# A change to a kernel

A Trainium2 kernel in Tile. Each change is traced through the code before it is run; then its result is given, and at the end why.

## The inputs

From the reference program:

~~~python
kernel_name = 'mk_prb_d1_jaxref_r2_e63069'
_drawn_inputs = setup_inputs
def setup_inputs(seed: int=0):
    np.random.seed(seed)
    _w = jnp.asarray
    def _L0_attn_setup():
        import jax, jax.numpy as jnp
        import numpy as np
        B, N, DM, H = (1, 1024, 512, 16)
        CURV = 1.0
        key = jax.random.key(seed)
        ks = jax.random.split(key, 5)
        s = 1.0 / np.sqrt(DM)
        x = jax.random.normal(ks[0], (B, N, DM), dtype=jnp.float32)
        Wq = jax.random.uniform(ks[1], (DM, DM), jnp.float32, -s, s)
        Wk = jax.random.uniform(ks[2], (DM, DM), jnp.float32, -s, s)
        Wv = jax.random.uniform(ks[3], (DM, DM), jnp.float32, -s, s)
        Wo = jax.random.uniform(ks[4], (DM, DM), jnp.float32, -s, s)
        return {'x': x, 'Wq': Wq, 'Wk': Wk, 'Wv': Wv, 'Wo': Wo}
    _L0_attn_in = _L0_attn_setup()
    def _L0_ffn_setup():
        import jax, jax.numpy as jnp
        import numpy as np
        INT4_QMAX = 7.0
        def simulate_quantize_int4(w):
            scale = jnp.max(jnp.abs(w)) / INT4_QMAX
            q = jnp.clip(jnp.round(w / scale), -8.0, 7.0)
            return q * scale
        key = jax.random.key(seed)
        k_x, k_w, k_bias, k_a, k_b = jax.random.split(key, 5)
        d_in, features, rank = (512, 512, 16)
        x = jax.random.normal(k_x, (4, 4096, d_in), dtype=jnp.float32)
        kernel = jax.random.normal(k_w, (d_in, features), dtype=jnp.float32)
        bias = jax.random.normal(k_bias, (features,), dtype=jnp.float32)
        a = jax.random.normal(k_a, (d_in, rank), dtype=jnp.float32) * (1.0 / np.sqrt(d_in))
        b = jax.random.normal(k_b, (rank, features), dtype=jnp.float32) * 0.01
        return {'x': x, 'kernel': kernel, 'bias': bias, 'a': a, 'b': b}
    _L0_ffn_in = _L0_ffn_setup()
    _d = {'L0_attn_x': _L0_attn_in['x'], 'L0_attn_Wq': _L0_attn_in['Wq'], 'L0_attn_Wk': _L0_attn_in['Wk'], 'L0_attn_Wv': _L0_attn_in['Wv'], 'L0_attn_Wo': _L0_attn_in['Wo'], 'L0_ffn_kernel': _L0_ffn_in['kernel'], 'L0_ffn_bias': _L0_ffn_in['bias'], 'L0_ffn_a': _L0_ffn_in['a'], 'L0_ffn_b': _L0_ffn_in['b']}
    _x0 = _d['L0_attn_x']
    _d['L0_attn_x'] = jax.random.normal(jax.random.fold_in(jax.random.key(seed), 1), (8, 1024, 512), dtype=_x0.dtype)
    del _x0
    return _d
def setup_inputs(seed=0):
    import zlib
    import numpy as np
    out = dict(_drawn_inputs(seed))
    spreads = {}
    factors = {'L0_attn_Wq': 8.0,
     'L0_attn_Wk': 8.0,
     'L0_attn_Wv': 8.0,
     'L0_attn_Wo': 8.0,
     'L0_ffn_a': 8.0,
     'L0_ffn_b': 8.0}
    for name, (base, spread) in spreads.items():
        noise = np.random.default_rng([zlib.crc32(name.encode()), seed]).standard_normal(out[name].shape)
        drawn = base * np.exp(spread * noise) if base else spread * noise
        out[name] = jnp.asarray(drawn.astype(out[name].dtype))
    for name, factor in factors.items():
        out[name] = (out[name] * factor).astype(out[name].dtype)
    return out
~~~

## The kernel

This version passes the check below.

~~~python
import concourse.bass as bass
import concourse.tile as tile
from collections import deque
from concourse import mybir
from concourse._compat import with_exitstack
from concourse.masks import make_identity
F32 = mybir.dt.float32
F32R = mybir.dt.float32r
AF = mybir.ActivationFunctionType
ALU = mybir.AluOpType
AX = mybir.AxisListType
P = 128
HD = 32
N = 1024
HALF = 512
KT = 8
D = 512
DC = 4
LN_EPS = 1e-5
ROUND = 12582912.0
SQRT_SET = 3
KR = 102
NORM_LEAST = 16.0
T_MM = 0.216
def r_(ap):
    return ap.bitcast(F32R)
class Fast:
    def __init__(self, ctx, tc, x, WqT, WkT, WvT, WoT, Wf, bias, laT, lb, out, least):
        self.tc, self.nc = tc, tc.nc
        self.x, self.out, self.least = x, out, least
        self.W = dict(q=WqT, k=WkT, v=WvT, o=WoT, f=Wf)
        self.bias, self.laT, self.lb = bias, laT, lb
        self.B = x.shape[0] // N
        self.const = ctx.enter_context(tc.tile_pool(name="const", bufs=1))
        self.pool = ctx.enter_context(tc.tile_pool(name="work", bufs=1))
        self.dram = ctx.enter_context(tc.tile_pool(name="dram", bufs=2, space=bass.MemoryType.DRAM))
        self.ps = ctx.enter_context(tc.tile_pool(name="ps", bufs=1, space=bass.MemoryType.PSUM))
        self.uid = 0
        self.events = {}
        self.now = -1000
        self.prologue = True
        self.flip = 0
    def t(self, shape, tag, bufs=1, pool=None):
        self.uid += 1
        return (pool or self.pool).tile(shape, F32, tag=tag, name=f"{tag}_{self.uid}", bufs=bufs)
    def m(self, shape):
        self.uid += 1
        tag = "m"
        if self.prologue:
            self.flip = (self.flip + 1) % 4
            if self.flip:
                return self.ps.tile([P, 2 * HALF], F32, tag="psc", name=f"mp_{self.uid}", bufs=3)[
                    : shape[0], : shape[1]
                ]
        return self.ps.tile(shape, F32, tag=tag, name=f"m_{self.uid}", bufs=1)
    def at(self, step, f, *args):
        assert step > self.now, (step, self.now)
        self.events.setdefault(step, []).append((f, args))
    def setup(self):
        nc = self.nc
        self.ident = self.const.tile([P, P], F32, tag="ident", name="ident")
        make_identity(nc, self.ident)
        self.head_sum = self.const.tile([P, HD], F32, tag="head_sum", name="head_sum")
        nc.gpsimd.memset(self.head_sum, 0.0)
        for h in range(4):
            nc.gpsimd.memset(self.head_sum[h * HD : (h + 1) * HD, h : h + 1], 1.0)
        self.ones = self.const.tile([P, P], F32, tag="ones", name="ones")
        nc.gpsimd.memset(self.ones, 1.0)
        def constant(value, name):
            c = self.const.tile([P, 1], F32, tag=name, name=name)
            nc.gpsimd.memset(c, value)
            return c
        self.b_zero = constant(0.0, "b_zero")
        self.b_one = constant(1.0, "b_one")
        self.b_m1 = constant(-1.0, "b_m1")
        self.b_eps = constant(LN_EPS, "b_eps")
        self.fg = self.const.tile([64, 4], F32, tag="fg", name="fg")
        for rows, values in ((slice(0, 32), (0.0, 2.0, 2.0, 0.0)), (slice(32, 64), (1.0, 0.0, 0.0, 1.0))):
            for i, v in enumerate(values):
                nc.gpsimd.memset(self.fg[rows, i : i + 1], v)
        self.norm_min = self.const.tile([64, P], F32, tag="norm_min", name="norm_min")
        nc.gpsimd.memset(self.norm_min, 3e38)
    def split_weight(self, which, scratch, layout):
        nc = self.nc
        w = self.t([P, DC, D], "opq", 2)
        hi = self.t([P, DC, D], "opk", 2)
        src = self.W[which].rearrange("(c p) o -> p c o", p=P)
        for c in range(DC):
            nc.scalar.dma_start(w[:, c, :], src[:, c, :])
        if which == "f":
            self.quantise(w)
        nc.scalar.activation(r_(hi), w, AF.Copy)
        nc.vector.tensor_tensor(r_(w), w, hi, ALU.subtract)
        for i, part in enumerate((hi, w)):
            layout(scratch, i, part)
    def quantise(self, wf):
        nc = self.nc
        flat = wf.rearrange("p c o -> p (c o)")
        most = self.t([P, 1], "q_most")
        least = self.t([P, 1], "q_least")
        nc.vector.tensor_reduce(most, flat, AX.X, ALU.max)
        nc.vector.tensor_reduce(least, flat, AX.X, ALU.min)
        nc.vector.scalar_tensor_tensor(most, least, -1.0, most, ALU.mult, ALU.max)
        row = self.m([1, P])
        nc.tensor.transpose(row, most, self.ident)
        one = self.t([1, 1], "q_one")
        nc.vector.tensor_reduce(one, row, AX.X, ALU.max)
        every = self.m([P, 1])
        nc.tensor.matmul(every, self.ones[0:1, :], one, start=True, stop=True)
        scale = self.t([P, 1], "q_scale")
        inv = self.t([P, 1], "q_inv")
        nc.vector.tensor_scalar(scale, every, 1.0 / 7.0, None, ALU.mult)
        nc.vector.reciprocal(inv, scale)
        nc.vector.tensor_scalar(flat, flat, inv, ROUND, ALU.mult, ALU.add)
        nc.vector.tensor_scalar(flat, flat, ROUND, -8.0, ALU.subtract, ALU.max)
        nc.vector.tensor_scalar(flat, flat, 7.0, None, ALU.min)
        la = self.t([16, D], "aT", 2)
        lb = self.t([16, D], "aT", 2)
        nc.scalar.dma_start(la, self.laT)
        nc.scalar.dma_start(lb, self.lb)
        for c in range(DC):
            ab = self.m([P, D])
            nc.tensor.matmul(ab, la[:, c * P : (c + 1) * P], lb, start=True, stop=True)
            nc.vector.scalar_tensor_tensor(wf[:, c, :], wf[:, c, :], scale, ab, ALU.mult, ALU.add)
    def weights_qk(self):
        nc, dram = self.nc, self.dram
        self.wqk_d = dram.tile([DC, P, 2, 2, DC, P], F32, tag="wqk_d", name="wqk_d", bufs=1)
        for i, which in enumerate("qk"):
            def layout(d, j, part, i=i):
                for g in range(DC):
                    nc.sync.dma_start(d[g, :, i, j, :, :], part[:, :, g * P : (g + 1) * P])
            self.split_weight(which, self.wqk_d, layout)
    def weights_v(self):
        nc, dram = self.nc, self.dram
        self.wv_d = dram.tile([2, P, 2, DC, 2 * P], F32, tag="wv_d", name="wv_d", bufs=1)
        def layout(d, j, part):
            for h in range(2):
                nc.sync.dma_start(d[h, :, j, :, :], part[:, :, h * 2 * P : (h + 1) * 2 * P])
        self.split_weight("v", self.wv_d, layout)
    def weights_big(self):
        nc, dram = self.nc, self.dram
        self.big_d = {}
        for which in "fo":
            self.big_d[which] = dram.tile([P, 2, DC, D], F32, tag=f"w{which}_d", name=f"w{which}_d", bufs=1)
            def layout(d, j, part):
                nc.sync.dma_start(d[:, j, :, :], part)
            self.split_weight(which, self.big_d[which], layout)
        self.bias2 = self.const.tile([2, D], F32, tag="bias2", name="bias2")
        b0 = self.t([1, D], "row", 6)
        b1 = self.t([1, D], "row", 6)
        nc.scalar.dma_start(b0, self.bias)
        nc.vector.tensor_copy(r_(b1), b0)
        nc.vector.tensor_tensor(r_(b0), b0, b1, ALU.subtract)
        nc.sync.dma_start(self.bias2[0:1, :], b1)
        nc.sync.dma_start(self.bias2[1:2, :], b0)
    def load_wqk(self, g):
        self.wqk = self.t([P, 2, 2, DC, P], "wqk")
        self.nc.sync.dma_start(self.wqk, self.wqk_d[g])
    def load_wv(self, h):
        self.wv = self.t([P, 2, DC, 2 * P], "wv")
        self.nc.sync.dma_start(self.wv, self.wv_d[h])
    def load_big(self, which):
        self.big = self.t([P, 2, DC, D], "big")
        self.nc.sync.dma_start(self.big, self.big_d[which])
    def passes(self, po, lhs, rhs, last=True):
        nc = self.nc
        n = 0
        for c in range(DC):
            for i, j in ((0, 0), (0, 1), (1, 0)):
                nc.tensor.matmul(po, r_(lhs(i, c)), r_(rhs(j, c)), start=(n == 0), stop=(last and n == 11))
                n += 1
                yield
    def ln_load(self, b, hf):
        self.xin = getattr(self, "xin", {})
        for j in range(4):
            xt = self.t([P, D], "row", 6)
            r0 = b * N + hf * HALF + j * P
            self.nc.sync.dma_start(xt, self.x[r0 : r0 + P, :])
            self.xin[b, hf * 4 + j] = xt
    def ln_stats(self, b, hf):
        nc = self.nc
        mv = self.t([P, 4, 2], "mv", 2)
        for j in range(4):
            stats = self.t([P, nc.vector.BN_STATS_DIM], "stats", 2)
            nc.vector.bn_stats(stats, self.xin[b, hf * 4 + j])
            nc.vector.bn_aggr(mv[:, j, :], stats)
        rs = self.t([P, 4], "rs", 2)
        ve = self.t([P, 4], "ve", 2)
        nt = self.t([P, 4], "nt_", 2)
        var = mv[:, :, 1]
        nc.vector.tensor_scalar(ve, var, LN_EPS, None, ALU.add)
        nc.scalar.activation(rs, ve, AF.Sqrt, bias=self.b_zero)
        nc.vector.reciprocal(rs, rs)
        nc.vector.tensor_tensor(nt, rs, rs, ALU.mult)
        nc.vector.tensor_tensor(nt, nt, ve, ALU.mult)
        nc.vector.tensor_scalar(nt, nt, -0.5, 1.5, ALU.mult, ALU.add)
        nc.vector.tensor_tensor(rs, rs, nt, ALU.mult)
        for j in range(4):
            xt = self.xin[b, hf * 4 + j]
            nc.gpsimd.tensor_scalar(xt, xt, mv[:, j, 0:1], rs[:, j : j + 1], ALU.subtract, ALU.mult)
    def ln_item(self, b, t):
        nc = self.nc
        if t == 0:
            self.xnT = self.t([P, 2, DC, N], "xnT")
        xnT = self.xnT
        xt = self.xin.pop((b, t))
        ptr = self.m([P, DC * P])
        for c in range(DC):
            nc.tensor.transpose(ptr[:, c * P : (c + 1) * P], xt[:, c * P : (c + 1) * P], self.ident)
            yield 0.11
        yield None
        src = ptr.rearrange("p (c j) -> p c j", c=DC)
        hi = xnT[:, 0, :, t * P : (t + 1) * P]
        lo = xnT[:, 1, :, t * P : (t + 1) * P]
        nc.scalar.copy(r_(hi), src)
        nc.vector.tensor_tensor(r_(lo), src, hi, ALU.subtract)
    def project_item(self, b, g, w, hf):
        nc = self.nc
        if w == 0 and hf == 0:
            self.raw = [self.t([P, N], f"raw{i}") for i in range(2)]
            self.n2 = self.t([64, N], "hi")
            self.sq = {}
        raw, wqk, xnT = self.raw, self.wqk, self.xnT
        pp = self.m([P, HALF])
        cols = slice(hf * HALF, (hf + 1) * HALF)
        for _ in self.passes(pp, lambda i, c: wqk[:, w, i, c, :], lambda i, c: xnT[:, i, c, cols]):
            yield T_MM
        if w == 1 and hf == 1:
            bg = b * DC + g + 1
            if bg < self.B * DC:
                self.load_wqk(bg % DC)
        yield None
        sq = self.t([P, HALF], "sq", 2)
        self.sq[w] = sq
        nc.scalar.activation(sq, pp, AF.Square, bias=self.b_zero)
        nc.vector.tensor_copy(raw[w][:, cols], pp)
    def square_sums_item(self, b, g, hf):
        nc = self.nc
        sq, n2 = self.sq, self.n2
        pn = self.m([64, HALF])
        for w in range(2):
            nc.tensor.matmul(pn[w * HD : (w + 1) * HD, :], self.head_sum, sq[w], start=True, stop=True)
            yield 0.46
        yield None
        nc.vector.tensor_copy(n2[:, hf * HALF : (hf + 1) * HALF], pn)
        if hf == 1:
            raw = self.raw
            n = self.now
            self.nt = self.t([64, P], "nt")
            for w in range(2):
                nc.sync.dma_start(
                    self.nt[w * 32 : (w + 1) * 32, :], n2[w * HD : w * HD + 4, :].rearrange("h (s j) -> h s j", j=P)
                )
            st = dict(raw=raw, nt=self.nt, bg=(b, g))
            self.at(n + 2, self.norms, st)
    def norms(self, st):
        nc = self.nc
        nt = st["nt"]
        nc.vector.tensor_tensor(self.norm_min, self.norm_min, nt, ALU.min)
        fg = self.fg
        r = self.t([64, P], "nr")
        xy = self.t([64, 2, P], "nxy")
        hi = self.t([64, 2, P], "nhi")
        lo = self.t([64, 2, P], "nlo")
        nc.vector.tensor_scalar(r, nt, 1.0, None, ALU.subtract)
        nc.vector.reciprocal(r, r)
        nc.vector.tensor_scalar(xy[:, 0, :], nt, fg[:, 1:2], fg[:, 0:1], ALU.mult, ALU.add)
        nc.vector.tensor_scalar(xy[:, 1, :], nt, fg[:, 3:4], fg[:, 2:3], ALU.mult, ALU.add)
        for i in range(2):
            nc.vector.tensor_tensor(xy[:, i, :], xy[:, i, :], r, ALU.mult)
        nb = self.dram.tile([2, 4, N], F32, tag="nb", name=f"nb_{self.now}", bufs=2)
        nd = self.dram.tile([2, 6, 4, N], F32, tag="nd", name=f"nd_{self.now}", bufs=2)
        for w in range(2):
            rows = slice(w * 32, (w + 1) * 32)
            nc.sync.dma_start(nb[w].rearrange("h (s j) -> (h s) j", j=P), xy[rows, 1 - w, :])
        nc.vector.tensor_copy(r_(hi), xy)
        nc.vector.tensor_tensor(r_(lo), xy, hi, ALU.subtract)
        for w, parts in ((0, (hi, lo, hi)), (1, (hi, hi, lo))):
            rows = slice(w * 32, (w + 1) * 32)
            for i, part in enumerate(parts):
                dst = nd[w, 2 * i : 2 * i + 2].rearrange("e h (s j) -> (h s) e j", j=P)
                nc.sync.dma_start(dst, part[rows, :, :])
        st["nd"] = nd
        st["nb"] = nb
        st["od"] = self.dram.tile([2, 2, P, N], F32, tag="od", name=f"od_{self.now}", bufs=2)
        n = self.now
        self.spread(st, 0)
        self.at(n + 3, self.scale, st, 0)
    def spread(self, st, w):
        bc = self.t([P, N], "hi")
        for h in range(4):
            self.nc.sync.dma_start(bc[h * HD : (h + 1) * HD, :], st["nb"][w, h].partition_broadcast(HD))
        st["bc"] = bc
    def scale(self, st, w):
        nc = self.nc
        raw = st["raw"][w]
        nc.vector.scalar_tensor_tensor(raw, raw, -2.0 if w == 0 else 1.0, st["bc"], ALU.mult, ALU.mult)
        hi = self.t([P, N], "hi")
        nc.scalar.copy(r_(hi), raw)
        nc.sync.dma_start(st["od"][w, 0], hi)
        n = self.now
        self.at(n + 1, self.scale_lo, st, w, hi)
    def scale_lo(self, st, w, hi):
        nc = self.nc
        raw = st["raw"][w]
        nc.vector.tensor_tensor(r_(raw), raw, hi, ALU.subtract)
        nc.sync.dma_start(st["od"][w, 1], raw)
        if w == 0:
            self.spread(st, 1)
            self.at(self.now + 2, self.scale, st, 1)
            return
        b, g = st["bg"]
        pr = (b * DC + g) * 2
        self.at(max(self.now + 1, pr * 16 - 15), self.operands, st, 0, pr)
        self.at(max(self.now + 2, pr * 16 + 1), self.operands, st, 1, pr + 1)
    def operands(self, st, i, pair):
        nc = self.nc
        ops = []
        for w, tag in ((0, "opq"), (1, "opk")):
            op = self.t([KR, 2, N], tag, 2)
            for j, part in enumerate((0, 0, 1) if w == 0 else (0, 1, 0)):
                src = st["od"][w, part, i * 64 : (i + 1) * 64, :].rearrange("(h d) n -> d h n", h=2)
                nc.sync.dma_start(op[j * HD : (j + 1) * HD, :, :], src)
            nc.sync.dma_start(op[96:KR, :, :], st["nd"][w, :, 2 * i : 2 * i + 2, :])
            ops.append(op)
        self.ops[pair] = ops
    def value_item(self, b, h, t):
        nc = self.nc
        if t == 0:
            self.v[b, h] = [self.t([P, KT, P], "v", 3) for _ in range(2)]
        v, xnT, wv = self.v[b, h], self.xnT, self.wv
        pv = self.m([P, 2 * P])
        toks = slice(t * P, (t + 1) * P)
        for _ in self.passes(pv, lambda i, c: xnT[:, i, c, toks], lambda i, c: wv[:, i, c, :]):
            yield T_MM / 2
        if t == KT - 1:
            self.load_wv(1 - h)
        yield None
        for k in range(2):
            nc.vector.tensor_copy(v[k][:, t, :], pv[:, k * P : (k + 1) * P])
    def value_sum_item(self, b, h):
        nc = self.nc
        v = self.v[b, h]
        vs = self.t([P, 2 * P], "vs")
        for k in range(2):
            part = vs[:, k * P : (k + 1) * P]
            nc.gpsimd.tensor_tensor(part, v[k][:, 0, :], v[k][:, 1, :], ALU.add)
            for t in range(2, KT):
                nc.gpsimd.tensor_tensor(part, part, v[k][:, t, :], ALU.add)
        yield 0.0
        yield None
        yield None
        yield None
        pv = self.m([P, 4])
        for i in range(4):
            for hf in range(2):
                nc.tensor.matmul(
                    pv[hf * 64 : (hf + 1) * 64, i : i + 1],
                    vs[:, i * 64 : (i + 1) * 64],
                    self.ones[:, 0:1],
                    start=True,
                    stop=True,
                )
                yield 0.16
        yield None
        sv = self.t([P, 4], "sv", 2)
        nc.vector.tensor_copy(sv, pv)
        self.sv[b, h] = sv
    def ffn_load(self, b, t):
        xr = self.t([P, D], "row", 6)
        r0 = b * N + t * P
        self.nc.sync.dma_start(xr, self.x[r0 : r0 + P, :])
        return xr
    def ffn_item(self, b, t):
        nc = self.nc
        if t == 0:
            self.park[b] = self.dram.tile([KT, P, D], F32, tag="park", name=f"park_{b}", bufs=2)
        xnT, big = self.xnT, self.big
        xr = self.ffn_load(b, t)
        po = self.m([P, D])
        toks = slice(t * P, (t + 1) * P)
        nc.tensor.matmul(po, r_(self.ones2), r_(self.bias2), start=True, stop=False)
        yield T_MM
        n = 0
        for c in range(DC):
            for i, j in ((0, 0), (0, 1), (1, 0)):
                nc.tensor.matmul(po, r_(xnT[:, i, c, toks]), r_(big[:, j, c, :]), start=False, stop=(n == 11))
                n += 1
                yield T_MM
        if t == KT - 1:
            self.load_big("o")
        yield None
        nc.vector.tensor_tensor(xr, po, xr, ALU.add)
        nc.sync.dma_start(self.park[b][t], xr)
    def out_load(self, b, t):
        nc = self.nc
        aT = self.t([P, 2, DC, P], "aT", 2)
        nc.sync.dma_start(aT, self.attn[b][t])
        pk = self.t([P, D], "row", 6)
        nc.sync.dma_start(pk, self.park[b][t])
        self.out_in[b, t] = (aT, pk)
    def out_item(self, b, t):
        nc = self.nc
        if (b, t) not in self.out_in:
            self.out_load(b, t)
        if t + 1 < KT:
            self.out_load(b, t + 1)
        aT, pk = self.out_in.pop((b, t))
        big = self.big
        po = self.m([P, D])
        for _ in self.passes(po, lambda i, c: aT[:, i, c, :], lambda i, c: big[:, i, c, :]):
            yield T_MM
        if t == KT - 1 and b + 1 < self.B:
            self.load_big("f")
        yield None
        nc.vector.tensor_tensor(pk, po, pk, ALU.add)
        r0 = b * N + t * P
        nc.sync.dma_start(self.out[r0 : r0 + P, :], pk)
    def scores(self, i):
        nc = self.nc
        pair, kt, hh = i // 16, (i % 16) // 2, i % 2
        opq, opk = self.ops[pair]
        psc = self.ps.tile([P, N], F32, tag="psc", name=f"psc_{i}", bufs=3)
        for hf in range(2):
            cols = slice(hf * HALF, (hf + 1) * HALF)
            nc.tensor.matmul(
                psc[:, cols], r_(opk[:, hh, kt * P : (kt + 1) * P]), r_(opq[:, hh, cols]), start=True, stop=True
            )
        self.psc[i] = psc
    def act1(self, i):
        nc = self.nc
        w = self.t([P, N], "w", 6)
        self.w[i] = w
        if self.by_square(i):
            nc.scalar.activation(w, self.psc[i], AF.Square, bias=self.b_one)
        else:
            nc.scalar.activation(w, self.psc[i], AF.Relu, bias=self.b_zero)
    @staticmethod
    def by_square(i):
        return i % 3 != 2
    def mid(self, i):
        nc = self.nc
        w = self.w[i]
        if self.by_square(i):
            nc.gpsimd.tensor_scalar(w, w, -1.0, 0.0, ALU.add, ALU.max)
        else:
            nc.vector.scalar_tensor_tensor(w, self.psc[i], 2.0, w, ALU.add, ALU.mult)
    def act2(self, i):
        self.nc.scalar.activation(self.w[i], self.w[i], AF.Sqrt, bias=self.b_zero)
    def weight(self, i):
        self.nc.vector.scalar_tensor_tensor(self.w[i], self.psc.pop(i), 0.0, self.w[i], ALU.max, ALU.subtract)
    def presum(self, i):
        pair, kt, hh = i // 16, (i % 16) // 2, i % 2
        if kt % 2 == 1:
            ws = self.t([P, N], "ws", 5)
            self.nc.gpsimd.tensor_tensor(ws, self.w[i - 2], self.w[i], ALU.add)
            self.ws[pair, kt // 2, hh] = ws
    def average(self, pair, kt):
        nc = self.nc
        b, g, pr = pair // 8, (pair % 8) // 2, pair % 2
        if kt == 0:
            self.pav[pair] = self.ps.tile([P, HALF], F32, tag="pav", name=f"pav_{pair}", bufs=1)
        pav = self.pav[pair]
        v = self.v[b, g // 2][g % 2]
        for hf in range(2):
            for hh in range(2):
                q = hf * 2 + hh
                c0 = pr * 64 + hh * HD
                nc.tensor.matmul(
                    pav[q * HD : (q + 1) * HD, :],
                    v[:, kt, c0 : c0 + HD],
                    self.w[pair * 16 + kt * 2 + hh][:, hf * HALF : (hf + 1) * HALF],
                    start=(kt == 0),
                    stop=(kt == KT - 1),
                )
        for hh in range(2):
            if kt % 2 == 1:
                self.w.pop(pair * 16 + kt * 2 + hh)
                self.w.pop(pair * 16 + kt * 2 - 2 + hh)
    def den_item(self, pair, part):
        nc = self.nc
        pd = self.m([P, HALF])
        for k in range(2):
            for hf in range(2):
                for hh in range(2):
                    q = hf * 2 + hh
                    ws = self.ws[pair, part * 2 + k, hh]
                    nc.tensor.matmul(
                        pd[q * HD : (q + 1) * HD, :],
                        self.ones[:, 0:HD],
                        ws[:, hf * HALF : (hf + 1) * HALF],
                        start=(k == 0),
                        stop=(k == 1),
                    )
                    yield 0.235
        yield None
        ds = self.t([P, HALF], "ds", 2)
        nc.scalar.copy(ds, pd)
        if part == 0:
            self.dc[pair] = self.t([P, 2, 16], "dc", 2)
        dc = self.dc[pair]
        for q in range(4):
            nc.sync.dma_start(
                dc[q * HD : (q + 1) * HD, part, :], ds[q * HD : q * HD + 1, :].rearrange("o (p j) -> o p j", j=16)
            )
        if part == 1:
            self.at(self.now + 2, self.inverse, pair)
    def inverse(self, pair):
        nc = self.nc
        dc = self.dc.pop(pair)
        rec = self.t([P, 16], "rec", 2)
        nc.vector.scalar_tensor_tensor(rec, dc[:, 0, :], float(N), dc[:, 1, :], ALU.add, ALU.add)
        nc.vector.reciprocal(rec, rec)
        rd = self.dram.tile([4, HALF], F32, tag="rd", name=f"rd_{pair}", bufs=2)
        nc.sync.dma_start(rd.rearrange("q (p j) -> (q p) j", j=16), rec)
        rb = self.t([P, HALF], "ds", 2)
        for q in range(4):
            nc.sync.dma_start(rb[q * HD : (q + 1) * HD, :], rd[q].partition_broadcast(HD))
        self.at(self.now + 3, self.normalise, pair, rb)
    def evacuate(self, pair):
        nc = self.nc
        b, g, pr = pair // 8, (pair % 8) // 2, pair % 2
        o = self.t([P, HALF], "o", 1)
        sv = self.sv[b, g // 2]
        i = (g % 2) * 2 + pr
        nc.vector.tensor_scalar(o, self.pav.pop(pair), sv[:, i : i + 1], None, ALU.add)
        self.o[pair] = o
    def normalise(self, pair, rb):
        nc = self.nc
        b, g, pr = pair // 8, (pair % 8) // 2, pair % 2
        if pair % 8 == 0:
            self.attn[b] = self.dram.tile([KT, P, 2, DC, P], F32, tag="attn", name=f"attn_{b}", bufs=2)
        o = self.o.pop(pair)
        hi = self.t([P, HALF], "oh", 1)
        nc.vector.tensor_tensor(o, o, rb, ALU.mult)
        nc.scalar.copy(r_(hi), o)
        nc.vector.tensor_tensor(r_(o), o, hi, ALU.subtract)
        for hf in range(2):
            for j, part in enumerate((hi, o)):
                dst = self.attn[b][hf * 4 : (hf + 1) * 4, pr * 64 : (pr + 1) * 64, j, g, :].rearrange("t p j -> p t j")
                nc.sync.dma_start(dst, part[hf * 64 : (hf + 1) * 64, :].rearrange("p (t j) -> p t j", j=P))
    def run(self):
        nc = self.nc
        self.ops, self.v, self.sv, self.park, self.attn, self.out_in = {}, {}, {}, {}, {}, {}
        self.psc, self.w, self.ws, self.pav, self.dc, self.o = {}, {}, {}, {}, {}, {}
        B = self.B
        S = 128
        self.ln_load(0, 0)
        self.setup()
        self.ones2 = self.ones[0:2, :]
        self.weights_qk()
        T = B * S
        items = deque()
        def add(b0, due, cost, f, *args):
            items.append((b0, due, cost, f, args))
        for b in range(B):
            s = b * S
            for t in range(KT):
                add(-10000, s - 28, 0.44, self.ln_item, b, t)
            def project(g):
                nb, due = s + g * 32 - 30, s + g * 32 - 16
                for hf in range(2):
                    for w in range(2):
                        add(nb, due, 12 * T_MM, self.project_item, b, g, w, hf)
                    add(nb, due, 0.92, self.square_sums_item, b, g, hf)
            def value(h):
                for t in range(KT):
                    add(-10000, s + 64 * h - 3, 6 * T_MM, self.value_item, b, h, t)
                add(-10000, s + 64 * h + 4, 1.28, self.value_sum_item, b, h)
            def ffn(t0, t1):
                for t in range(t0, t1):
                    add(-10000, s + S - 36, 13 * T_MM, self.ffn_item, b, t)
            project(0)
            value(0)
            project(1)
            if b:
                for t in range(KT):
                    add(s + 20, s + 44, 12 * T_MM, self.out_item, b - 1, t)
            project(2)
            value(1)
            ffn(0, 2)
            project(3)
            ffn(2, 8)
        self.ln_stats(0, 0)
        self.ln_load(0, 1)
        self.load_wqk(0)
        n_first = 8 + 6
        self.now = -200
        done_weights = False
        def run_events():
            for f, args in self.events.pop(self.now, ()):
                f(*args)
        def drain(gen):
            for c in gen:
                if c is None:
                    self.now += 1
                    run_events()
        for k in range(8):
            if k == 4:
                self.ln_stats(0, 1)
            drain(items.popleft()[3](0, k))
        for k in range(6):
            it = items.popleft()
            drain(it[3](*it[4]))
        self.weights_v()
        self.load_wv(0)
        for k in range(9):
            it = items.popleft()
            drain(it[3](*it[4]))
        while any(k <= -15 for k in self.events):
            self.now += 1
            run_events()
        assert 0 in self.ops, (self.now, self.events.keys())
        ev = [(k, fa) for k, fa in self.events.items()]
        self.weights_big()
        self.load_big("f")
        self.now = -1
        self.events = {max(k, 0): fa for k, fa in ev}
        self.prologue = False
        for b in range(1, B):
            s = b * S
            self.at(s - 62, self.ln_load, b, 0)
            self.at(s - 54, self.ln_stats, b, 0)
            self.at(s - 36, self.ln_load_when, b)
        self.scores(0)
        cur = None
        credit = 0.0
        urgent = None
        i = 0
        while i < T + 4 or items or self.events or cur is not None:
            self.now = i
            run_events()
            if i < T:
                self.act1(i)
            if i + 1 < T:
                self.scores(i + 1)
            if i < T:
                self.mid(i)
            if 0 <= i - 1 < T:
                self.act2(i - 1)
                self.weight(i - 1)
            if 0 <= i - 2 < T:
                self.presum(i - 2)
                if i % 8 == 1 and i > 8:
                    items.appendleft((i, i + 1, 1.88, self.den_item, ((i - 2) // 16, (i - 2) % 16 // 8)))
                    urgent = i + 2
            av = i % 2 == 0 and 0 <= i - 4 < T
            if av:
                j = (i - 4) // 2
                pair, kt = j // KT, j % KT
                self.average(pair, kt)
                if kt == KT - 1:
                    self.at(i + 1, self.evacuate, pair)
            rate, cum = 0.0, 0.0
            for b0, due, cost, f, args in items:
                cum += cost
                if due <= i + 160:
                    rate = max(rate, cum / max(due - i, 1))
                else:
                    break
            credit += rate + (-0.47 if av else 0.47) if i < T else 1e9
            credit = min(credit, 4.0) if i < T else 1e9
            while credit > 0 or urgent is not None and i >= urgent:
                if cur is None:
                    if not items or items[0][0] > i:
                        break
                    it = items.popleft()
                    cur = it[3](*it[4])
                    if it[3] == self.den_item:
                        urgent = None
                c = next(cur, "end")
                if c == "end":
                    cur = None
                elif c is None:
                    break
                else:
                    credit -= c
            i += 1
            if i == T:
                for t in range(KT):
                    items.append((i + 16, i + 20, 12 * T_MM, self.out_item, (B - 1, t)))
        mn = self.t([64, 1], "mn")
        nc.vector.tensor_reduce(mn, self.norm_min, AX.X, ALU.min)
        row = self.t([1, 64], "mnr")
        nc.sync.dma_start(row, mn)
        one = self.t([1, 1], "mn1")
        nc.vector.tensor_reduce(one, row, AX.X, ALU.min)
        nc.vector.tensor_scalar(one, one, NORM_LEAST, None, ALU.is_ge)
        nc.sync.dma_start(self.least, one)
    def ln_load_when(self, b):
        self.ln_load(b, 1)
        self.at(self.now + 4, self.ln_stats, b, 1)
@with_exitstack
def fast_block(ctx, tc, *args):
    Fast(ctx, tc, *args).run()
def kernel(**inputs):
    import numpy as np
    import concourse.bacc as bacc
    from concourse.bass_utils import run_bass_kernel_spmd
    x = np.asarray(inputs["L0_attn_x"])
    B, N_, D_ = x.shape
    def transposed(name):
        return np.ascontiguousarray(np.asarray(inputs[name]).T)
    arrays = {
        "x": np.ascontiguousarray(x.reshape(B * N_, D_)),
        "WqT": transposed("L0_attn_Wq"),
        "WkT": transposed("L0_attn_Wk"),
        "WvT": transposed("L0_attn_Wv"),
        "WoT": transposed("L0_attn_Wo"),
        "Wf": np.ascontiguousarray(inputs["L0_ffn_kernel"]),
        "bias": np.ascontiguousarray(inputs["L0_ffn_bias"]).reshape(1, D_),
        "laT": transposed("L0_ffn_a"),
        "lb": np.ascontiguousarray(inputs["L0_ffn_b"]),
    }
    nc = bacc.Bacc("TRN2", target_bir_lowering=False, num_devices=1)
    args = [
        nc.dram_tensor(f"in_{n}", a.shape, mybir.dt.from_np(a.dtype), kind="ExternalInput").ap()
        for n, a in arrays.items()
    ]
    args.append(nc.dram_tensor("out_0", (B * N_, D_), F32, kind="ExternalOutput").ap())
    args.append(nc.dram_tensor("least", (1, 1), F32).ap())
    nc.scalar.add_instruction(
        mybir.InstLoadActFuncSet(
            name=nc.get_next_instruction_name(),
            engine=mybir.EngineType.Activation,
            ins=[],
            outs=[],
            act_func_set_id=SQRT_SET,
        )
    )
    with tile.TileContext(nc) as tc:
        fast_block(tc, *args)
    r = run_bass_kernel_spmd(nc, [{f"in_{n}": a for n, a in arrays.items()}], core_ids=[0])
    return r.results[0]["out_0"].reshape(B, N_, D_)
~~~

## The check

Each version is built for the chip and then run in the instruction-level simulator with its race detector on. The run must end, and the outputs must be finite and agree with the reference within bounds. A version can fail by a data race, a semaphore race, a deadlock, NaN or inf, wrong values, a read of memory that it has not written, or a refusal by the build. The simulator fills memory that was never written with NaN and refuses most reads of bytes that still belong to an earlier tile. Tile gives a tile its slot at its first write; tiles of one tag take their slots in the order in which the code first writes them, while other ready work may be reordered; a deadlock over slots is found when the kernel is built.

## Change 1, to the kernel above

~~~diff
--- before.py
+++ after.py
@@ -258,10 +258,9 @@
         nt = st["nt"]
         nc.vector.tensor_tensor(self.norm_min, self.norm_min, nt, ALU.min)
         fg = self.fg
-        r = self.t([64, P], "nr")
         xy = self.t([64, 2, P], "nxy")
         hi = self.t([64, 2, P], "nhi")
-        lo = self.t([64, 2, P], "nlo")
+        lo, r = xy, hi[:, 0, :]
         nc.vector.tensor_scalar(r, nt, 1.0, None, ALU.subtract)
         nc.vector.reciprocal(r, r)
         nc.vector.tensor_scalar(xy[:, 0, :], nt, fg[:, 1:2], fg[:, 0:1], ALU.mult, ALU.add)
@@ -341,7 +340,7 @@
     def value_sum_item(self, b, h):
         nc = self.nc
         v = self.v[b, h]
-        vs = self.t([P, 2 * P], "vs")
+        vs = self.t([P, 2 * P], "ds", 2)
         for k in range(2):
             part = vs[:, k * P : (k + 1) * P]
             nc.gpsimd.tensor_tensor(part, v[k][:, 0, :], v[k][:, 1, :], ALU.add)
@@ -429,22 +428,15 @@
         self.psc[i] = psc
     def act1(self, i):
         nc = self.nc
-        w = self.t([P, N], "w", 6)
+        w = self.t([P, N], "w", 7)
         self.w[i] = w
-        if self.by_square(i):
-            nc.scalar.activation(w, self.psc[i], AF.Square, bias=self.b_one)
+        nc.scalar.activation(w, self.psc[i], AF.Relu, bias=self.b_zero)
+    def mid(self, i):
+        w = self.w[i]
+        if i % 2:
+            self.nc.gpsimd.scalar_tensor_tensor(w, w, 2.0, w, ALU.add, ALU.mult)
         else:
-            nc.scalar.activation(w, self.psc[i], AF.Relu, bias=self.b_zero)
-    @staticmethod
-    def by_square(i):
-        return i % 3 != 2
-    def mid(self, i):
-        nc = self.nc
-        w = self.w[i]
-        if self.by_square(i):
-            nc.gpsimd.tensor_scalar(w, w, -1.0, 0.0, ALU.add, ALU.max)
-        else:
-            nc.vector.scalar_tensor_tensor(w, self.psc[i], 2.0, w, ALU.add, ALU.mult)
+            self.nc.vector.scalar_tensor_tensor(w, self.psc[i], 2.0, w, ALU.add, ALU.mult)
     def act2(self, i):
         self.nc.scalar.activation(self.w[i], self.w[i], AF.Sqrt, bias=self.b_zero)
     def weight(self, i):
@@ -473,10 +465,6 @@
                     start=(kt == 0),
                     stop=(kt == KT - 1),
                 )
-        for hh in range(2):
-            if kt % 2 == 1:
-                self.w.pop(pair * 16 + kt * 2 + hh)
-                self.w.pop(pair * 16 + kt * 2 - 2 + hh)
     def den_item(self, pair, part):
         nc = self.nc
         pd = self.m([P, HALF])
@@ -639,10 +627,11 @@
             if 0 <= i - 1 < T:
                 self.act2(i - 1)
                 self.weight(i - 1)
-            if 0 <= i - 2 < T:
-                self.presum(i - 2)
-                if i % 8 == 1 and i > 8:
-                    items.appendleft((i, i + 1, 1.88, self.den_item, ((i - 2) // 16, (i - 2) % 16 // 8)))
+            if i % 2 and 0 <= i - 5 < T:
+                j = (i - 5) // 4 * 4 + 2 + (i - 5) % 4 // 2
+                self.presum(j)
+                if j % 8 == 7:
+                    items.appendleft((i, i + 1, 1.88, self.den_item, (j // 16, j % 16 // 8)))
                     urgent = i + 2
             av = i % 2 == 0 and 0 <= i - 4 < T
             if av:
~~~

### Trace

1. The diff, hunk by hunk.
- `norms`: tags "nr" and "nlo" go; `lo` becomes `xy`, `r` becomes `hi[:, 0, :]` ([64, 128]).
- `value_sum_item`: `vs` ([128, 256]) moves from tag "vs" to tag "ds", 2 slots.
- `act1`/`mid`: tag "w" goes from 6 to 7 slots; `act1` is always Relu; odd `i` gets `gpsimd.scalar_tensor_tensor(w, w, 2.0, w, ...)`, even `i` the VectorE form reading `psc`.
- `average`: the `self.w.pop` lines go; these are Python dictionary entries and carry no instruction or wait.
- `run`: `presum(j)` is issued on odd steps from 5; `den_item` is queued at `j % 8 == 7`. Tags "ws" (5), "w", PSUM "m".

2. Aliases in `norms`. Does `hi` overwrite `r` too early? `r` is written by `tensor_scalar(r, nt, 1.0, ...)` and `reciprocal(r, r)`, and last read in `tensor_tensor(xy[:, i, :], xy[:, i, :], r, ALU.mult)`. `tensor_copy(r_(hi), xy)` comes after that loop and writes both halves, so nothing unwritten is read. `tensor_tensor(r_(lo), xy, hi, ALU.subtract)` now overwrites `xy`, which the two `nb` DMAs read. Those DMAs are traced earlier on the same tile, and Tile tracks write-after-read, so `nb` gets the full values. One oddity remains: `hi` now has a plain float32 writer besides its `r_` writer; its readers are DMAs and VectorE, no matmul.

3. Values in `mid`. Let s be the score in `psc`. Even `i`: w = (s + 2)·relu(s). Odd `i`: w = (relu(s) + 2)·relu(s). Both give s² + 2s for s > 0 and 0 otherwise, matching the old max((s+1)² − 1, 0). `act1` writes all of `w` first. Sqrt never sees a negative number.

4. Legality of the new GpSimd instruction. Operands: `w` three times, SBUF, float32, [128, 1024], all starting at partition 0. The Trainium skill, GPSIMD Engine Reference, bars PSUM for that engine; the branch that reads `psc` is VectorE, with a single PSUM input. In-place use keeps each element on its own partition, so no core reads another core's output. Does GpSimd accept `scalar_tensor_tensor` at all? In the passing kernel every such call is on `nc.vector`, and the printed `nc.gpsimd` calls are only `memset`, `tensor_scalar` and `tensor_tensor`. The Trainium skill does not say whether this opcode exists on GpSimd, and the builder's lines are left out. The question stays open as a possible refusal. GpSimd neighbours: `presum` reads other `w` tiles, with Tile's dependencies on `weight`.

5. The `presum` index. j = (i−5)//4·4 + 2 + ((i−5)%4)//2. i=5→2, 7→3, 9→6, 11→7, 13→10, 15→11, 17→14, 19→15, 21→18. Every j has j%4 in {2, 3}, so kt is odd and `ws` is written each time; coverage equals the old set. Middle: i=513, i−5=508 → 510. Last: T = 1024, i=1025 → 1022, i=1027 → 1023, and `i < T + 4` still holds at 1027. If the loop reaches i=1029, i−5 = 1024 fails `< T`. `weight(j)` ran at step j+1, at most i−2, so `w[j-2]` and `w[j]` are final. With the old pops, `average(0, 1)` at step 6 would have dropped `w[1]`, `w[3]` before `presum(3)` at step 7; their removal avoids that.

6. Tag "w", 7 slots. `w[n]` is first written at step n and, from n = 7 on, needs a slot that an earlier `w` tile has freed. Last readers: `w[0]` step 5 (`presum(2)`), `w[1]` step 7 (`presum(3)`), `w[2]` step 6 (`average`, kt=1), `w[3]` step 7. Longest life: `w[1]`, steps 1 to 7; `w[8]` is written at step 8. At step 7 `w[1]`..`w[7]` are live, exactly 7. `act1(7)` takes the slot of `w[0]`, freed at step 5. The count fits.

7. Space. One more "w" slot: +4096 bytes per partition. Removed: "nr" 512, "nlo" 1024, "vs" 1024, total −2560. Net +1536. The removals suggest a tight budget, so the total is formed, per partition, in bytes:
opq 16384, opk 16384, aT 8192, row 12288, wqk 8192, wv 8192, big 16384, xnT 32768, raw0 and raw1 8192, hi 4096, sq 4096, v 12288, w 28672, ws 20480, ds 4096, o 2048, oh 2048: sum 204800.
nt 512, nxy 1024, nhi 1024, mnr 256, dc 256, rec 128: 3200 → 208000.
Constants: ident 512, ones 512, head_sum 128, norm_min 512, bias2 2048: 3712 → 211712.
Small tiles, unpadded: five q_ tiles 20, mv 64, stats about 48, rs/ve/nt_ 96, sv 32, mn and mn1 8, four b_ 16, fg 16: 300 → 212012. Padded to 32 bytes each (5×32, 64, 64, 192, 64, 64, 128, 32): 768 → 212480.
The Trainium skill, SBUF — State Buffer, gives about 208 KiB usable, about 212,800 bytes. Margin roughly 300 to 800 bytes. At 128-byte padding the 24 small slots take 3072 and rec 256: 214912, over the limit, while the old version would be 213376, also over; the old one passes, so that padding is excluded. It fits narrowly, if the limit is about 208 KiB.

8. Tag "ws", 5 slots. Writes at steps 5, 7, 9, 11, then 13, 15. The sixth (step 15) needs the first slot. `den_item(0, 0)` is queued at step 11 with `urgent = 13`; it starts by 13 unless the current item hits `yield None` breaks. `value_sum_item` has four of these and, though none is current at these steps, could delay a later `den_item` to about four steps after it is queued, with matmuls issued about a step later. The `presum` four steps after the queueing would then be traced before its slot's reader. A cycle needs `den_item` matmuls to wait on that GpSimd write: they need only the four earlier `ws` tiles and "m". The scheduler may reorder ready work, so none follows.

9. Tag "ds", now three kinds of tile. `ds` is freed by its `dc` DMAs at once. `rb` lives from `inverse` to `normalise`, three steps. `vs` lives from its GpSimd sums to the `pv` matmuls, three breaks later; no `den_item` starts while it is `cur`. Worst case: `vs` live, `inverse` writes `rb`: two slots. If `rb` is live first, `vs` takes the slot of the earlier `ds`. The following `ds` waits for `vs` or `rb`; `rb` release needs `normalise`, hence `evacuate`: for pair 0 at step 19, while `den_item(0, 1)` starts at 19 or later and `normalise` five steps after its end. `pv` in "m" is written before the next `pd`, and frees `vs`. No cycle. `vs` is fully written for k = 0, 1 before reading 256 columns.

10. Tail. The last `den_item` is queued at step 1027 with start 1027, in front of the `out_item`s that start at 1040. Its matmuls run at 1027, the copy at 1028, `inverse` 1030, `normalise` 1033; `evacuate(63)` is at 1027. `attn` is complete before 1040.

11. Weighing. Indices, values, slots and aliases close by the printed lines. Two risks concern the build: the GpSimd opcode, which no printed line either allows or refuses, and an SBUF margin under 1 KiB. Neither is shown to fail. The riskiest traceable access is `presum(3)` reading `w[1]` at step 7, closed by `self.t([P, N], "w", 7)`. The forecast is a pass, with a refusal by the build as the likely failure otherwise.

Verdict before the run: it passes the check (chance of passing: 52 in 100).

### Result

The version was refused by the build.

~~~text
ValueError: I-650: Engine Pool is invalid for TensorScalarPtr instruction. Must be DVE. A scalar_tensor_tensor runs only on the Vector engine (DVE), and the compiler refuses the program. Use nc.vector.scalar_tensor_tensor
  line 721, in kernel: fast_block(tc, *args)
  line 684, in fast_block: Fast(ctx, tc, *args).run()
  line 626, in run: self.mid(i)
  line 437, in mid: self.nc.gpsimd.scalar_tensor_tensor(w, w, 2.0, w, ALU.add, ALU.mult)
~~~

## Trying a fix

Step 4 left this open as a possible refusal. I-650 names `mid`'s odd branch, `self.nc.gpsimd.scalar_tensor_tensor`, as Vector-only. The repair must form the same square root from accepted GpSimd operations without scratch space: add one, multiply in place, and let `act2` subtract one through `b_m1`.

~~~diff
--- before.py
+++ after.py
@@ -435,9 +435,10 @@
         w = self.w[i]
         if i % 2:
-            self.nc.gpsimd.scalar_tensor_tensor(w, w, 2.0, w, ALU.add, ALU.mult)
+            self.nc.gpsimd.tensor_scalar(w, w, 1.0, 0.0, ALU.add, ALU.max)
+            self.nc.gpsimd.tensor_tensor(w, w, w, ALU.mult)
         else:
             self.nc.vector.scalar_tensor_tensor(w, self.psc[i], 2.0, w, ALU.add, ALU.mult)
     def act2(self, i):
-        self.nc.scalar.activation(self.w[i], self.w[i], AF.Sqrt, bias=self.b_zero)
+        self.nc.scalar.activation(self.w[i], self.w[i], AF.Sqrt, bias=self.b_m1 if i % 2 else self.b_zero)
     def weight(self, i):
         self.nc.vector.scalar_tensor_tensor(self.w[i], self.psc.pop(i), 0.0, self.w[i], ALU.max, ALU.subtract)
~~~

For r = relu(s), the odd path gives sqrt((r + 1)² − 1), equal to sqrt(r(r + 2)). Rounded r + 1 and its square stay at least one, so the root sees no negative input, and r = 0 gives zero. Rounding resembles the old square path. No tile is added. The remaining risks are the SBUF margin below 1 KiB from step 7 and slot order in "ws" and "ds", both previously hidden by the refusal; a pass is likelier. Chance of passing: 77 in 100.

The patched version deadlocked.

~~~text
DeadlockException: Deadlock detected!
Tile wv_981_6679 (needed by I-6680, InstDMACopy from kernel.py::161) is waiting for a slot of tag 'wv' of pool 'work' (bufs=1); all of that tag's slots are held by wv_737_5043.
Tile wqk_938_6337 (needed by I-6338, InstDMACopy from kernel.py::158) is waiting for a slot of tag 'wqk' of pool 'work' (bufs=1); all of that tag's slots are held by wqk_813_5519.
Tile m_876_5940 (needed by I-5941, InstMatmult from kernel.py::209) is waiting for a slot of tag 'm' of pool 'ps' (bufs=1); all of that tag's slots are held by m_871_5910.
Tile row_865_5885 (needed by I-5886, InstDMACopy from kernel.py::178) is waiting for a slot of tag 'row' of pool 'work' (bufs=6); all of that tag's slots are held by row_763_5222, row_764_5224, row_765_5226, row_766_5228, row_863_5881, row_864_5883.
[cut]
~~~

### A second try, on top of the first

The I-650 refusal is gone; a deadlock it hid shows in the lines printed before the cut. `row_763` to `row_766` are `ln_load(2, 0)` and `row_863` onward is `ln_load(2, 1)`, fixed at step 220. The first two of these fill "row"; 865 and 866 need `ln_item(2, 0)` and `(2, 1)`, whose first `m_876` waits for `m_871`. By the numbering, `m_871` is likely `ffn_item(1, 7)`: its input row follows 866, so its sum cannot be evacuated. The change's `presum` hunk moved `den_item` from step 217 to 219, likely delaying that last feed-forward item past the load at step 220. A repair can trace `ln_load(b, 1)` after it; chaining it there holds for every batch, whereas another fixed step would rest on pacing again.

~~~diff
--- before.py
+++ after.py
@@ -389,4 +389,6 @@
         if t == KT - 1:
             self.load_big("o")
+            if b + 1 < self.B:
+                self.at(self.now + 1, self.ln_load_when, b + 1)
         yield None
         nc.vector.tensor_tensor(xr, po, xr, ALU.add)
@@ -611,5 +613,4 @@
             self.at(s - 62, self.ln_load, b, 0)
             self.at(s - 54, self.ln_stats, b, 0)
-            self.at(s - 36, self.ln_load_when, b)
         self.scores(0)
         cur = None
~~~

If the last `ffn_item` reaches `yield None` at step n, the load runs at n + 1 and `ln_stats` at n + 5. Each `ln_item` breaks once, so item 4 starts at n + 5 or later, after that step's events. The feed-forward row now precedes all four loads, breaking the cycle without added space. The later load leaves less room before projection, though likely enough; a different slot cycle in the cut part remains the main risk. Chance of passing: 76 in 100.

The patched version passed the check.

The refusal and the deadlock are both cured for the check: the odd steps use opcodes GpSimd accepts, and the second-half load is traced after the last `ffn_item`. The run, not repeated on a chip, does not show that `m_871` was the last `ffn_item`'s, nor what delayed that item; both are inferences, and the rest of the deadlock message is cut. The first try's "must" was a choice: I-650 itself offers `nc.vector.scalar_tensor_tensor`. Given up is the fixed early start of that load, and each odd step's `mid` now issues two GpSimd instructions instead of one. The first-half load, `self.at(s - 62, self.ln_load, b, 0)`, still rests on a fixed step.

## Why change 1 failed

By the build's own message, an opcode must be allowed on the engine that issues it, whatever its operands. The starting kernel kept this one on `nc.vector` and gave GpSimd `tensor_scalar` in `mid`. The second fault's rule: loads that fill a tag's slots, and that are freed only by items queued after this one and waiting for it (here through the one-slot tag "m"), must not be traced ahead of a load of that tag that this item needs. Before the change, nothing but pacing kept the second-half load behind the last feed-forward row; both use the six "row" slots.

On a chip. The build refuses this version, so no program exists and nothing reaches a chip.

The trace in hindsight. Step 4 asked the right question, noted that in the passing kernel "every such call is on `nc.vector`", and left it "open as a possible refusal". Step 11 went wrong: "Neither is shown to fail. [...] The forecast is a pass". It counted the lack of a printed rule in favour of the line. The code pointed the other way: all six earlier `scalar_tensor_tensor` calls are on `nc.vector`, and `by_square` spent a ScalarE Square so that GpSimd needed only `tensor_scalar`. That call is emitted at `i = 1` whatever the schedule, and should have decided the forecast.

The trace also missed the deadlock. It followed "w", "ws" and "ds", but not the items queued behind the later `den_item`, nor their "row" tiles beside loads set at fixed steps, so step 11's claim that the slots "close by the printed lines" was false as well. Two smaller slips did not bear on the result. Step 3's match with the old max((s+1)² − 1, 0) holds only for s ≥ −2, since the old form is positive below that. Step 6 counts seven live `w` tiles at step 7, but `w[2]` was last read at step 6, so six are live.

Step 7's narrow fit is borne out: the patched version changes no tile size or slot count, and it was built and passed.

To carry over. When a change moves an instruction to an engine on which the working kernel never issues that opcode, here `scalar_tensor_tensor` on `nc.gpsimd`, legal operands do not settle it: the opcode itself must be allowed on that engine, and `scalar_tensor_tensor` is VectorE only. When it also moves queued work, check that work and the items queued behind it against loads fixed to a step that share their slots.
